# A change to a kernel

A Trainium2 kernel in raw Bass. Each change is traced through the code before it is run; then its result is given, and at the end why.

## The inputs

From the reference program:

~~~python
kernel_name = 'mk_conv_seq_d1_conv_nhwc512_r2_ec8667'
_drawn_inputs = setup_inputs
def setup_inputs(seed: int=0):
    np.random.seed(seed)
    _w = jnp.asarray
    def _rec_inputs():
        import jax
        import jax.numpy as jnp
        _gk = jax.random.key(seed)
        x = -0.000125 + 0.9999 * jax.random.normal(jax.random.fold_in(_gk, 1), (16, 32, 32, 256), jnp.float32)
        return x
    x = _rec_inputs()
    def _L0_conv_setup():
        import jax, jax.numpy as jnp
        import numpy as np
        C = 256
        def _maxpool2x2(x):
            B, H, W, Cc = x.shape
            return x.reshape(B, H // 2, 2, W // 2, 2, Cc).max(axis=(2, 4))
        key = jax.random.key(seed)
        ks = jax.random.split(key, 6)
        x = jax.random.normal(ks[0], (16, 32, 32, C), dtype=jnp.float32)
        s = lambda k, i, o: jax.random.normal(k, (i, o), dtype=jnp.float32) / np.sqrt(i)
        W_theta = s(ks[1], C, C // 8)
        W_phi = s(ks[2], C, C // 8)
        W_g = s(ks[3], C, C // 2)
        W_o = s(ks[4], C // 2, C)
        gamma = jnp.float32(0.7)
        return {'x': x, 'W_theta': W_theta, 'W_phi': W_phi, 'W_g': W_g, 'W_o': W_o, 'gamma': gamma}
    _L0_conv_all = _L0_conv_setup()
    _L0_conv_in = {k: v for k, v in _L0_conv_all.items() if k in ('W_theta', 'W_phi', 'W_g', 'W_o', 'gamma')}
    del _L0_conv_all
    return {'x': x, 'L0_conv_W_theta': _L0_conv_in['W_theta'], 'L0_conv_W_phi': _L0_conv_in['W_phi'], 'L0_conv_W_g': _L0_conv_in['W_g'], 'L0_conv_W_o': _L0_conv_in['W_o'], 'L0_conv_gamma': _L0_conv_in['gamma']}
def setup_inputs(seed=0):
    import zlib
    import numpy as np
    out = dict(_drawn_inputs(seed))
    spreads = {}
    factors = {}
    for name, (base, spread) in spreads.items():
        noise = np.random.default_rng([zlib.crc32(name.encode()), seed]).standard_normal(out[name].shape)
        drawn = base * np.exp(spread * noise) if base else spread * noise
        out[name] = jnp.asarray(drawn.astype(out[name].dtype))
    for name, factor in factors.items():
        out[name] = (out[name] * factor).astype(out[name].dtype)
    return out
~~~

## The kernel

This version passes the check below.

~~~python
import concourse.bass as bass
from concourse import mybir
from contextlib import ExitStack
B, H, W, C = 16, 32, 32, 256
P = 128
DK = C // 8
DV = C // 2
Q = H * W
NK = Q // 4
WIN = 4
TILES = Q // P
CC = C // P
KC = NK // P
HALF = Q // 2
HT = TILES // 2
THETA = 3 * DK
STACK = THETA + 2
GW = C + 2
PROJ = P + DV
WARM = 8
def nonlocal_block(nc, xt, xn, w_proj, w_out, out):
    f32, f32r = mybir.dt.float32, mybir.dt.float32r
    ALU = mybir.AluOpType
    ACT = mybir.ActivationFunctionType
    AX = mybir.AxisListType
    ctx = ExitStack()
    with ctx:
        def sb(name, shape, dt=f32):
            return ctx.enter_context(nc.sbuf_tensor(name, shape, dt))
        def bank(name):
            return ctx.enter_context(nc.psum_tensor(name, [P, HALF], f32))
        def sem(name):
            return ctx.enter_context(nc.semaphore(name))
        ident = sb("ident", [P, P])
        w_sb = sb("w_sb", [P, CC, PROJ])
        w_hi, w_lo = sb("w_hi", [P, CC, PROJ], f32r), sb("w_lo", [P, CC, PROJ], f32r)
        wo_sb, w_og = sb("wo_sb", [P, C + 1]), sb("w_og", [P, C])
        wo_hi, wo_lo = sb("wo_hi", [P, C], f32r), sb("wo_lo", [P, C], f32r)
        x_t = sb("x_t", [P, 2, 2, CC, HALF])
        x_hi, x_lo = sb("x_hi", [P, 2, 2, CC, HALF], f32r), sb("x_lo", [P, 2, 2, CC, HALF], f32r)
        x_n = sb("x_n", [P, 2, 2, HT, C])
        y_sb = sb("y_sb", [P, 2, HT, C])
        theta = sb("theta", [P, 3, Q], f32r)
        phi = sb("phi", [P, 3, NK], f32r)
        g_max = sb("g_max", [P, NK])
        g_hi, g_lo = sb("g_hi", [P, NK], f32r), sb("g_lo", [P, NK], f32r)
        G_hi, G_lo = sb("G_hi", [P, 3, KC, GW], f32r), sb("G_lo", [P, 3, KC, GW], f32r)
        neg_parts = sb("neg_parts", [P, P])
        neg_hi, neg_lo = sb("neg_hi", [TILES, P], f32r), sb("neg_lo", [TILES, P], f32r)
        e_sb = sb("e_sb", [P, 4, HALF])
        e_hi, e_lo = sb("e_hi", [P, 2, 4, HALF], f32r), sb("e_lo", [P, 2, 4, HALF], f32r)
        r_sum = sb("r_sum", [P, TILES])
        proj = [bank("proj0"), bank("proj1")]
        score = [bank("score0"), bank("score1")]
        shift = [bank("shift0"), bank("shift1")]
        outb = [bank("out0"), bank("out1")]
        neg_bank = score[1]
        phi_max = outb[1][THETA:P, 0:NK]
        LAST = B - 1
        def value_bank(i, h):
            return shift[h] if i == 0 else proj[h]
        def mix_bank(i):
            return outb[0] if i < 2 else proj[0] if i == LAST else score[0]
        def out_bank(i, t):
            if i >= LAST - 1:
                return (outb[0], outb[1], shift[0], shift[1])[t % 4]
            return shift[t - 2] if t in (2, 3) else outb[t % 2]
        def shift_bank(i, n):
            if i == LAST:
                return (score[0], score[1], proj[1], score[0])[n]
            return shift[n % 2]
        w_in, wo_in, warm_ready = sem("w_in"), sem("wo_in"), sem("warm_ready")
        x0_in = sem("x0_in")
        xt_in = [[sem(f"xt_in{s}{h}") for h in range(2)] for s in range(2)]
        xn_in = [[sem(f"xn_in{s}{h}") for h in range(2)] for s in range(2)]
        neg_in = [sem(f"neg_in{s}") for s in range(3)]
        y_out = [sem(f"y_out{h}") for h in range(2)]
        fixed_ready, ident_zero, ident_ready = sem("fixed_ready"), sem("ident_zero"), sem("ident_ready")
        w_hi_ready, w_lo_ready = sem("w_hi_ready"), sem("w_lo_ready")
        wog_ready, wo_hi_ready, wo_lo_ready = sem("wog_ready"), sem("wo_hi_ready"), sem("wo_lo_ready")
        x0_hi_ready = [sem(f"x0_hi_ready{c}") for c in range(CC)]
        x0_lo_ready = sem("x0_lo_ready")
        x_hi_ready, x_lo_ready = sem("x_hi_ready"), sem("x_lo_ready")
        tp_ready, g_ready = sem("tp_ready"), sem("g_ready")
        theta_hi_ready, theta_lo_ready = sem("theta_hi_ready"), sem("theta_lo_ready")
        phi_pooled, phi_hi_ready, phi_lo_ready = sem("phi_pooled"), sem("phi_hi_ready"), sem("phi_lo_ready")
        g_pooled, g_hi_ready, g_lo_ready = sem("g_pooled"), sem("g_hi_ready"), sem("g_lo_ready")
        G_ready, G_hi_ready, G_lo_ready = sem("G_ready"), sem("G_hi_ready"), sem("G_lo_ready")
        score_ready, max_ready = sem("score_ready"), sem("max_ready")
        neg_hi_ready, neg_lo_ready = sem("neg_hi_ready"), sem("neg_lo_ready")
        neg_turned = sem("neg_turned")
        shifted_ready, e_ready, e_lo_ready = sem("shifted_ready"), sem("e_ready"), sem("e_lo_ready")
        out_ready, r_ready, y_ready = sem("out_ready"), sem("r_ready"), sem("y_ready")
        block = ctx.enter_context(nc.Block())
        def loads(i):
            return 16 * (i // 2 + 1)
        def loads_t(i, h):
            return loads(i) - 16 if i % 2 == 0 and h == 0 else loads(i)
        def neg_loads(i):
            return 32 * (i // 3 + 1)
        def max_row(i, r):
            return theta[THETA + r:THETA + r + 1, i % 3, :].bitcast(f32).rearrange("r (t n) -> r t n", t=TILES)
        def real(i):
            return 0 <= i < B
        @block.sync
        def _(sp):
            def load_t(i, h):
                if i >= 2:
                    sp.wait_ge(x_lo_ready, 2 * (i - 2) + h + 1)
                sp.dma_start(x_t[:, i % 2, h], xt[i, h]).then_inc(xt_in[i % 2][h], 16)
            def load_n(i, h):
                if i >= 2:
                    sp.wait_ge(y_ready, TILES * (i - 2) + HT * h + HT)
                sp.dma_start(x_n[:, i % 2, h], xn[i, h]).then_inc(xn_in[i % 2][h], 16)
            def max_into_stack(i):
                sp.wait_ge(neg_lo_ready, i + 1)
                sp.dma_start(max_row(i, 1), neg_lo[:, :].bitcast(f32)).then_inc(neg_in[i % 3], 16)
            def store(i, h):
                sp.wait_ge(y_ready, TILES * i + HT * h + HT)
                sp.dma_start(out[i, h], y_sb[:, h]).then_inc(y_out[h], 16)
            sp.dma_start(w_sb[:, :, :], w_proj).then_inc(w_in, 16)
            sp.dma_start(x_t[:, 0, 0], xt[0, 0]).then_inc(x0_in, 16)
            load_t(0, 1)
            sp.dma_start(wo_sb[:, :], w_out).then_inc(wo_in, 16)
            for i in (1, 2):
                for h in range(2):
                    load_t(i, h)
            for h in range(2):
                load_n(0, h)
            for h in range(2):
                load_t(3, h)
            max_into_stack(0)
            for s in range(2, LAST):
                a, b, d = s, s - 1, s - 2
                max_into_stack(b)
                for h in range(2):
                    if a + 2 < B:
                        load_t(a + 2, h)
                store(d, 0)
                for h in range(2):
                    load_n(b, h)
                store(d, 1)
            max_into_stack(LAST - 1)
            for h in range(2):
                load_n(LAST - 1, h)
            store(LAST - 2, 0)
            load_n(LAST, 0)
            max_into_stack(LAST)
            store(LAST - 2, 1)
            load_n(LAST, 1)
            store(LAST - 1, 0)
            store(LAST - 1, 1)
            store(LAST, 0)
            sp.wait_ge(y_ready, TILES * LAST + 6)
            sp.dma_start(out[LAST, 1, :, 0:2, :], y_sb[:, 1, 0:2, :]).then_inc(y_out[1], 16)
            sp.wait_ge(y_ready, TILES * LAST + 8)
            sp.dma_start(out[LAST, 1, :, 3:4, :], y_sb[:, 1, 3:4, :]).then_inc(y_out[1], 16)
            sp.wait_ge(y_out[0], 16 * B)
            sp.wait_ge(y_out[1], 16 * (B + 2))
        @block.tensor
        def _(pe):
            def first_project():
                for n, c in ((0, 0), (1, 0), (0, 1), (1, 1), (2, 1), (2, 0)):
                    if n == 0:
                        pe.wait_ge(x0_hi_ready[c], 1)
                        pe.wait_ge(w_hi_ready, 1)
                    elif n == 1:
                        pe.wait_ge(w_lo_ready, 1)
                    else:
                        pe.wait_ge(x0_lo_ready, 2 - c)
                    w, x = ((w_hi, x_hi), (w_lo, x_hi), (w_hi, x_lo))[n]
                    last = nc.tensor.matmul(proj[0][:, :], w[:, c, 0:P], x[:, 0, 0, c, :],
                                            start=(n == 0 and c == 0), stop=(n == 2 and c == 0))
                last.then_inc(tp_ready, 1)
            def project(i, h, cols, bank_, done):
                for c in range(CC):
                    for n, (w, x) in enumerate(((w_hi, x_hi), (w_lo, x_hi), (w_hi, x_lo))):
                        last = nc.tensor.matmul(bank_[:, :], w[:, c, cols:cols + P], x[:, i % 2, h, c, :],
                                                start=(c == 0 and n == 0), stop=(c == CC - 1 and n == 2))
                last.then_inc(done, 1)
            def theta_phi(i, h):
                if i == 1:
                    pe.wait_ge(theta_lo_ready, h + 1)
                    pe.wait_ge(phi_pooled, h + 1)
                elif i > 1:
                    pe.wait_ge(g_pooled, 2 * (i - 1) + h + 1)
                if i == 0:
                    pe.wait_ge(x0_lo_ready, CC + 1)
                else:
                    pe.wait_ge(x_lo_ready, 2 * i + h + 1)
                project(i, h, 0, proj[h], tp_ready)
            def values(i, h):
                if i > 0:
                    pe.wait_ge(theta_lo_ready, 2 * i + h + 1)
                    pe.wait_ge(phi_pooled, 2 * i + h + 1)
                project(i, h, P, value_bank(i, h), g_ready)
            def scores(i, n):
                if n == 0:
                    pe.wait_ge(theta_lo_ready, 2 * i + 2)
                    pe.wait_ge(phi_lo_ready, i + 1)
                    if i == 1 or i == LAST:
                        pe.wait_ge(max_ready, 4 * (i - 1) + 3)
                    elif i > 1:
                        pe.wait_ge(G_lo_ready, i + 1)
                elif n == 1:
                    if i > 0:
                        pe.wait_ge(neg_lo_ready, i)
                else:
                    pe.wait_ge(max_ready, 4 * i + n - 1)
                for k in range(2):
                    t = 2 * n + k
                    last = nc.tensor.matmul(score[n % 2][:, NK * k:NK * (k + 1)],
                                            theta[0:THETA, i % 3, P * t:P * (t + 1)], phi[0:THETA, i % 3, :],
                                            start=(k == 0), stop=True, skip_group_check=True)
                last.then_inc(score_ready, 1)
            def turn_max(i):
                if i == 0:
                    pe.wait_ge(ident_ready, 1)
                    pe.wait_ge(fixed_ready, 4)
                pe.wait_ge(max_ready, 4 * i + 4)
                nc.tensor.transpose(neg_bank[:, 0:P], neg_parts[:, :], ident[:, :]).then_inc(neg_turned, 1)
            def mix(i):
                if i == 0:
                    pe.wait_ge(wo_lo_ready, 1)
                elif i == 1:
                    pe.wait_ge(G_lo_ready, 1)
                elif i == LAST:
                    pe.wait_ge(g_pooled, 2 * i + 1)
                else:
                    pe.wait_ge(max_ready, 4 * (i - 1) + 3)
                pe.wait_ge(g_hi_ready, i + 1)
                pe.wait_ge(g_lo_ready, i + 1)
                n = 0
                for k in range(KC):
                    cells = slice(P * k, P * (k + 1))
                    for g, w in ((g_hi, wo_hi), (g_hi, wo_lo), (g_lo, wo_hi)):
                        last = nc.tensor.matmul(mix_bank(i)[:, C * k:C * (k + 1)], g[:, cells], w[:, :],
                                                start=(n == 0), stop=(n % 3 == 2), skip_group_check=True)
                        n += 1
                last.then_inc(G_ready, 1)
            def shifted(i, n):
                h, k = divmod(n, KC)
                if n == 0:
                    pe.wait_ge(neg_in[i % 3], neg_loads(i))
                if i == LAST:
                    if n == 0:
                        pe.wait_ge(max_ready, 4 * i + 3)
                    elif n == 1:
                        pe.wait_ge(neg_lo_ready, i + 1)
                    elif n == 2:
                        pe.wait_ge(g_pooled, 2 * i + 2)
                    else:
                        pe.wait_ge(e_ready, 4 * i + 1)
                elif n >= 2:
                    pe.wait_ge(e_ready, 4 * i + n - 1)
                elif i > 0:
                    pe.wait_ge(y_ready, TILES * (i - 1) + 2 + n + 1)
                else:
                    pe.wait_ge(g_pooled, n + 1)
                nc.tensor.matmul(shift_bank(i, n)[:, :], phi[0:STACK, i % 3, P * k:P * (k + 1)],
                                 theta[0:STACK, i % 3, HALF * h:HALF * (h + 1)],
                                 start=True, stop=True).then_inc(shifted_ready, 1)
            def output(i, t):
                h, w = divmod(t, HT)
                if t == 0:
                    pe.wait_ge(G_lo_ready, max(i + 1, 2))
                if t == 1 and real(i + 2):
                    pe.wait_ge(phi_lo_ready, i + 3)
                if i == LAST:
                    pe.wait_ge(y_ready, TILES * i + t - 4 + 1)
                elif t < 2:
                    if i > 0:
                        pe.wait_ge(y_ready, TILES * (i - 1) + 6 + t + 1)
                elif t < 4:
                    pe.wait_ge(e_ready, 4 * i + t + 1)
                elif i == LAST - 1:
                    pe.wait_ge(y_ready, TILES * i + t - 4 + 1)
                else:
                    pe.wait_ge(y_ready, TILES * i + (t - 4 if t < 6 else t - 2) + 1)
                cells = slice(P * w, P * (w + 1))
                n = 0
                for k in range(KC):
                    if w == 0:
                        pe.wait_ge(e_ready, 4 * i + KC * h + k + 1)
                    for e, G in ((e_hi, G_hi), (e_hi, G_lo), (e_lo, G_hi)):
                        if w == 0 and e is e_lo:
                            pe.wait_ge(e_lo_ready, 4 * i + KC * h + k + 1)
                        last = nc.tensor.matmul(out_bank(i, t)[:, 0:GW], e[:, i % 2, KC * h + k, cells], G[:, i % 3, k, :],
                                                start=(n == 0), stop=(n == 3 * KC - 1))
                        n += 1
                last.then_inc(out_ready, 1)
            def outputs(i, ts):
                for t in ts:
                    output(i, t)
            pe.wait_ge(warm_ready, 1)
            for n in range(WARM):
                nc.tensor.matmul(score[0][:, :], e_lo[:, 1, 3, 0:P], e_lo[:, 1, 3, :], start=True, stop=True)
            first_project()
            values(0, 0)
            theta_phi(0, 1)
            values(0, 1)
            scores(0, 0)
            scores(0, 1)
            theta_phi(1, 0)
            scores(0, 2)
            scores(0, 3)
            theta_phi(1, 1)
            values(1, 0)
            turn_max(0)
            mix(0)
            values(1, 1)
            theta_phi(2, 0)
            shifted(0, 0)
            scores(1, 0)
            shifted(0, 1)
            theta_phi(2, 1)
            mix(1)
            scores(1, 1)
            shifted(0, 2)
            values(2, 0)
            scores(1, 2)
            shifted(0, 3)
            values(2, 1)
            scores(1, 3)
            for s in range(2, B):
                a, b, d = s, s - 1, s - 2
                if s > 2:
                    for h in range(2):
                        theta_phi(a, h)
                        scores(b, h)
                        shifted(d, 2 + h)
                    for h in range(2):
                        values(a, h)
                        scores(b, 2 + h)
                if a < LAST:
                    outputs(d, (0, 1, 2))
                    turn_max(b)
                    outputs(d, (3, 4))
                    mix(a)
                    output(d, 5)
                    shifted(b, 0)
                    shifted(b, 1)
                    outputs(d, (6, 7))
            outputs(LAST - 2, (0, 1))
            turn_max(LAST - 1)
            scores(LAST, 0)
            outputs(LAST - 2, (2, 3))
            scores(LAST, 1)
            output(LAST - 2, 4)
            shifted(LAST - 1, 0)
            shifted(LAST - 1, 1)
            output(LAST - 2, 5)
            scores(LAST, 2)
            shifted(LAST - 1, 2)
            scores(LAST, 3)
            outputs(LAST - 2, (6, 7))
            shifted(LAST - 1, 3)
            turn_max(LAST)
            outputs(LAST - 1, (0, 1, 2, 3))
            shifted(LAST, 0)
            shifted(LAST, 1)
            shifted(LAST, 2)
            mix(LAST)
            output(LAST - 1, 4)
            shifted(LAST, 3)
            outputs(LAST - 1, (5, 6, 7))
            outputs(LAST, range(TILES))
        @block.scalar
        def _(act):
            def x_high(i, h):
                act.wait_ge(xt_in[i % 2][h], loads_t(i, h))
                if i >= 2:
                    act.wait_ge(g_ready, 2 * (i - 2) + h + 1)
                nc.scalar.copy(x_hi[:, i % 2, h], x_t[:, i % 2, h]).then_inc(x_hi_ready, 1)
            def first_x_high(c):
                act.wait_ge(x0_in, 16)
                nc.scalar.copy(x_hi[:, 0, 0, c, :], x_t[:, 0, 0, c, :]).then_inc(x0_hi_ready[c], 1)
            def theta_high(i, h):
                act.wait_ge(tp_ready, 2 * i + h + 1)
                nc.scalar.copy(theta[0:THETA, i % 3, HALF * h:HALF * (h + 1)],
                               proj[h][0:THETA, :]).then_inc(theta_hi_ready, 1)
            def phi_high(i):
                act.wait_ge(phi_pooled, 2 * i + 2)
                nc.scalar.copy(phi[0:DK, i % 3, :], phi_max)
                nc.scalar.copy(phi[DK:2 * DK, i % 3, :], phi_max).then_inc(phi_hi_ready, 1)
            def g_high(i):
                act.wait_ge(g_pooled, 2 * i + 2)
                if i > 0:
                    act.wait_ge(G_ready, i)
                nc.scalar.copy(g_hi[:, :], g_max[:, :]).then_inc(g_hi_ready, 1)
            def neg_high(i):
                act.wait_ge(neg_turned, i + 1)
                if i > 0:
                    act.wait_ge(neg_in[(i - 1) % 3], neg_loads(i - 1))
                nc.scalar.copy(neg_hi[:, :], neg_bank[0:TILES, 0:P]).then_inc(neg_hi_ready, 1)
                act.wait_ge(neg_hi_ready, i + 1)
                act.dma_start(max_row(i, 0), neg_hi[:, :].bitcast(f32)).then_inc(neg_in[i % 3], 16)
            def G_high(i):
                act.wait_ge(G_ready, i + 1)
                nc.scalar.copy(G_hi[:, i % 3, :, 0:C],
                               mix_bank(i)[:, :].rearrange("p (k c) -> p k c", k=KC)).then_inc(G_hi_ready, 1)
            def exps(i, n):
                h = n // KC
                act.wait_ge(shifted_ready, 4 * i + n + 1)
                if i >= 2:
                    act.wait_ge(out_ready, TILES * (i - 2) + HT * h + HT)
                nc.scalar.activation(e_hi[:, i % 2, n, :], shift_bank(i, n)[:, :], ACT.Exp)
                if i > 0:
                    act.wait_ge(e_lo_ready, 4 * (i - 1) + n + 1)
                nc.scalar.activation(e_sb[:, n, :], shift_bank(i, n)[:, :], ACT.Exp).then_inc(e_ready, 1)
            first_x_high(0)
            x_high(0, 1)
            theta_high(0, 0)
            act.wait_ge(wog_ready, 1)
            nc.scalar.copy(wo_hi[:, :], w_og[:, :]).then_inc(wo_hi_ready, 1)
            x_high(1, 0)
            x_high(1, 1)
            theta_high(0, 1)
            phi_high(0)
            theta_high(1, 0)
            g_high(0)
            x_high(2, 0)
            theta_high(1, 1)
            x_high(2, 1)
            neg_high(0)
            phi_high(1)
            G_high(0)
            g_high(1)
            theta_high(2, 0)
            exps(0, 0)
            exps(0, 1)
            theta_high(2, 1)
            G_high(1)
            phi_high(2)
            exps(0, 2)
            exps(0, 3)
            for s in range(2, B):
                a, b, d = s, s - 1, s - 2
                if s > 2:
                    for h in range(2):
                        theta_high(a, h)
                        exps(d, 2 + h)
                    phi_high(a)
                if a < LAST:
                    x_high(a + 1, 0)
                    x_high(a + 1, 1)
                if a < LAST:
                    g_high(a)
                neg_high(b)
                if a < LAST:
                    G_high(a)
                exps(b, 0)
                exps(b, 1)
            exps(LAST - 1, 2)
            neg_high(LAST)
            exps(LAST - 1, 3)
            g_high(LAST)
            exps(LAST, 0)
            exps(LAST, 1)
            G_high(LAST)
            exps(LAST, 2)
            exps(LAST, 3)
            act.wait_ge(y_ready, TILES * LAST + 7)
            act.dma_start(out[LAST, 1, :, 2:3, :], y_sb[:, 1, 2:3, :]).then_inc(y_out[1], 16)
        @block.gpsimd
        def _(pool):
            nc.gpsimd.memset(e_lo[:, 1, 3, :].bitcast(f32), 0.0).then_inc(warm_ready, 1)
            nc.gpsimd.memset(ident[:, :], 0.0).then_inc(ident_zero, 1)
            pool.wait_ge(ident_zero, 1)
            nc.gpsimd.affine_select(out=ident[:, :], in_=ident[:, :], compare_op=ALU.not_equal, fill=1.0,
                                    base=0, pattern=[[-1, P]], channel_multiplier=1).then_inc(ident_ready, 1)
            def x_low(i, h):
                pool.wait_ge(x_hi_ready, 2 * i + h)
                nc.gpsimd.tensor_tensor(x_lo[:, i % 2, h], x_t[:, i % 2, h], x_hi[:, i % 2, h].bitcast(f32),
                                        ALU.subtract).then_inc(x_lo_ready, 1)
            def e_low(i, n):
                pool.wait_ge(e_ready, 4 * i + n + 1)
                nc.gpsimd.tensor_tensor(e_lo[:, i % 2, n, :], e_sb[:, n, :], e_hi[:, i % 2, n, :].bitcast(f32),
                                        ALU.subtract).then_inc(e_lo_ready, 1)
            def g_low(i):
                pool.wait_ge(g_hi_ready, i + 1)
                nc.gpsimd.tensor_tensor(g_lo[:, :], g_max[:, :], g_hi[:, :].bitcast(f32),
                                        ALU.subtract).then_inc(g_lo_ready, 1)
            pool.wait_ge(wo_in, 16)
            nc.gpsimd.tensor_scalar(w_og[:, :], wo_sb[:, 0:C], wo_sb[:, C:C + 1], None, ALU.mult).then_inc(wog_ready, 1)
            pool.wait_ge(wo_hi_ready, 1)
            nc.gpsimd.tensor_tensor(wo_lo[:, :], w_og[:, :], wo_hi[:, :].bitcast(f32),
                                    ALU.subtract).then_inc(wo_lo_ready, 1)
            pool.wait_ge(x0_lo_ready, CC + 1)
            nc.gpsimd.sem_inc(x_lo_ready, 2)
            x_low(1, 0)
            x_low(1, 1)
            g_low(0)
            x_low(2, 0)
            x_low(2, 1)
            g_low(1)
            e_low(0, 0)
            e_low(0, 1)
            for s in range(2, B):
                a, b, d = s, s - 1, s - 2
                e_low(d, 2)
                e_low(d, 3)
                if a < LAST:
                    x_low(a + 1, 0)
                    g_low(a)
                    x_low(a + 1, 1)
                e_low(b, 0)
                e_low(b, 1)
            e_low(LAST - 1, 2)
            e_low(LAST - 1, 3)
            g_low(LAST)
            for n in range(4):
                e_low(LAST, n)
        @block.vector
        def _(dve):
            v = nc.vector
            def phi_pool(i, h):
                dve.wait_ge(tp_ready, 2 * i + h + 1)
                if h == 0 and i >= 3:
                    dve.wait_ge(y_ready, TILES * (i - 3) + TILES)
                v.tensor_reduce(phi_max[:, P * h:P * (h + 1)], proj[h][THETA:P, :].rearrange("p (w n) -> p n w", w=WIN),
                                AX.X, ALU.max).then_inc(phi_pooled, 1)
            def theta_low(i, h):
                rows, pixels = slice(DK, 2 * DK), slice(HALF * h, HALF * (h + 1))
                dve.wait_ge(theta_hi_ready, 2 * i + h + 1)
                v.tensor_tensor(theta[rows, i % 3, pixels], proj[h][rows, :], theta[rows, i % 3, pixels].bitcast(f32),
                                ALU.subtract).then_inc(theta_lo_ready, 1)
            def phi_low(i):
                dve.wait_ge(phi_hi_ready, i + 1)
                v.tensor_tensor(phi[2 * DK:THETA, i % 3, :], phi_max, phi[0:DK, i % 3, :].bitcast(f32),
                                ALU.subtract).then_inc(phi_lo_ready, 1)
            def g_pool(i, h):
                dve.wait_ge(g_ready, 2 * i + h + 1)
                if i > 0:
                    dve.wait_ge(g_lo_ready, i)
                v.tensor_reduce(g_max[:, P * h:P * (h + 1)], value_bank(i, h)[:, :].rearrange("p (w n) -> p n w", w=WIN),
                                AX.X, ALU.max).then_inc(g_pooled, 1)
            def maxima(i, n):
                dve.wait_ge(score_ready, 4 * i + n + 1)
                if n == 0 and i > 0:
                    dve.wait_ge(neg_turned, i)
                v.tensor_reduce(neg_parts[:, 2 * n:2 * n + 2], score[n % 2][:, :].rearrange("p (t k) -> p t k", t=2),
                                AX.X, ALU.max, negate=True).then_inc(max_ready, 1)
            def neg_low(i):
                dve.wait_ge(neg_hi_ready, i + 1)
                if i > 0:
                    dve.wait_ge(neg_in[(i - 1) % 3], neg_loads(i - 1))
                v.tensor_tensor(neg_lo[:, :], neg_bank[0:TILES, 0:P], neg_hi[:, :].bitcast(f32),
                                ALU.subtract).then_inc(neg_lo_ready, 1)
            def G_low(i):
                dve.wait_ge(G_hi_ready, i + 1)
                v.tensor_tensor(G_lo[:, i % 3, :, 0:C], mix_bank(i)[:, :].rearrange("p (k c) -> p k c", k=KC),
                                G_hi[:, i % 3, :, 0:C].bitcast(f32), ALU.subtract).then_inc(G_lo_ready, 1)
            def reciprocal(i, t):
                dve.wait_ge(out_ready, TILES * i + t + 1)
                v.reciprocal(r_sum[:, t:t + 1], out_bank(i, t)[:, C:C + 1]).then_inc(r_ready, 1)
            def finish(i, t):
                h, w = divmod(t, HT)
                if w == 0:
                    dve.wait_ge(xn_in[i % 2][h], loads(i))
                    if i > 0:
                        dve.wait_ge(y_out[h], 16 * i)
                dve.wait_ge(r_ready, TILES * i + t + 1)
                v.scalar_tensor_tensor(y_sb[:, h, w, :], out_bank(i, t)[:, 0:C], r_sum[:, t:t + 1],
                                       x_n[:, i % 2, h, w, :], ALU.mult, ALU.add).then_inc(y_ready, 1)
            v.memset(neg_parts[:, :], 0.0).then_inc(fixed_ready, 1)
            v.memset(phi[THETA:STACK, :, :].bitcast(f32), 1.0).then_inc(fixed_ready, 1)
            v.memset(G_hi[:, :, :, C:GW].bitcast(f32), 1.0).then_inc(fixed_ready, 1)
            v.memset(G_lo[:, :, :, C:GW].bitcast(f32), 0.0).then_inc(fixed_ready, 1)
            dve.wait_ge(w_in, 16)
            v.tensor_copy(w_hi[:, :, :], w_sb[:, :, :]).then_inc(w_hi_ready, 1)
            dve.wait_ge(w_hi_ready, 1)
            v.tensor_tensor(w_lo[:, :, :], w_sb[:, :, :], w_hi[:, :, :].bitcast(f32),
                            ALU.subtract).then_inc(w_lo_ready, 1)
            dve.wait_ge(x0_in, 16)
            v.tensor_copy(x_hi[:, 0, 0, 1, :], x_t[:, 0, 0, 1, :]).then_inc(x0_hi_ready[1], 1)
            for c in (1, 0):
                dve.wait_ge(x0_hi_ready[c], 1)
                v.tensor_tensor(x_lo[:, 0, 0, c, :], x_t[:, 0, 0, c, :], x_hi[:, 0, 0, c, :].bitcast(f32),
                                ALU.subtract).then_inc(x0_lo_ready, 1)
            def finishes(i, ts):
                for t in ts:
                    reciprocal(i, t)
                    finish(i, t)
            phi_pool(0, 0)
            dve.wait_ge(x_hi_ready, 1)
            v.tensor_tensor(x_lo[:, 0, 1], x_t[:, 0, 1], x_hi[:, 0, 1].bitcast(f32),
                            ALU.subtract).then_inc(x0_lo_ready, 1)
            theta_low(0, 0)
            g_pool(0, 0)
            phi_pool(0, 1)
            theta_low(0, 1)
            phi_low(0)
            g_pool(0, 1)
            maxima(0, 0)
            maxima(0, 1)
            phi_pool(1, 0)
            theta_low(1, 0)
            maxima(0, 2)
            maxima(0, 3)
            phi_pool(1, 1)
            theta_low(1, 1)
            neg_low(0)
            phi_low(1)
            g_pool(1, 0)
            G_low(0)
            g_pool(1, 1)
            phi_pool(2, 0)
            theta_low(2, 0)
            maxima(1, 0)
            phi_pool(2, 1)
            theta_low(2, 1)
            G_low(1)
            phi_low(2)
            maxima(1, 1)
            g_pool(2, 0)
            maxima(1, 2)
            g_pool(2, 1)
            maxima(1, 3)
            for s in range(2, B):
                a, b, d = s, s - 1, s - 2
                if s > 2:
                    for h in range(2):
                        phi_pool(a, h)
                        theta_low(a, h)
                        maxima(b, h)
                    phi_low(a)
                    g_pool(a, 0)
                    maxima(b, 2)
                    if a < LAST:
                        g_pool(a, 1)
                    maxima(b, 3)
                if a < LAST:
                    finishes(d, (0, 1))
                    neg_low(b)
                    finishes(d, (2, 3, 4, 5))
                    G_low(a)
                    finishes(d, (6, 7))
            finishes(LAST - 2, (0,))
            neg_low(LAST - 1)
            maxima(LAST, 0)
            finishes(LAST - 2, (1,))
            maxima(LAST, 1)
            finishes(LAST - 2, (2, 3, 4, 5))
            maxima(LAST, 2)
            maxima(LAST, 3)
            finishes(LAST - 2, (6,))
            neg_low(LAST)
            finishes(LAST - 2, (7,))
            g_pool(LAST, 1)
            finishes(LAST - 1, (0, 1, 2, 3, 4))
            G_low(LAST)
            finishes(LAST - 1, (5, 6, 7))
            finishes(LAST, range(TILES))
_INS = ["x", "L0_conv_W_theta", "L0_conv_W_phi", "L0_conv_W_g", "L0_conv_W_o", "L0_conv_gamma"]
def kernel(**inputs):
    import numpy as _np
    import concourse.bacc as _bacc
    from concourse import mybir as _mybir
    from concourse.bass_utils import run_bass_kernel_spmd as _run
    nc = _bacc.Bacc("TRN2", target_bir_lowering=False, num_devices=1)
    x, w_t, w_p, w_g, w_o, gamma = (_np.asarray(inputs[name]) for name in _INS)
    cells = x.reshape(B, 2, 8, 2, 16, 2, C)
    laid = {
        "in_xt": cells.transpose(0, 1, 6, 3, 5, 4, 2).reshape(B, 2, CC, P, HALF).transpose(0, 1, 3, 2, 4),
        "in_xn": cells.transpose(0, 1, 4, 2, 3, 5, 6).reshape(B, 2, P, HT, C),
        "in_w_proj": _np.concatenate([w_t, w_t, w_t, w_p, w_g], axis=1).reshape(CC, P, PROJ).transpose(1, 0, 2),
        "in_w_out": _np.concatenate([w_o, _np.broadcast_to(_np.reshape(gamma, (1, 1)), (P, 1))], axis=1),
    }
    arrays, args = {}, []
    for name, a in laid.items():
        arrays[name] = _np.ascontiguousarray(a)
        args.append(nc.dram_tensor(name, a.shape, _mybir.dt.from_np(a.dtype), kind="ExternalInput").ap())
    out = nc.dram_tensor("out", (B, 2, P, HT, C), _mybir.dt.float32, kind="ExternalOutput").ap()
    nonlocal_block(nc, *args, out)
    r = _run(nc, [arrays], core_ids=[0])
    y = r.results[0]["out"].reshape(B, 2, 16, 8, 2, 2, C).transpose(0, 1, 3, 4, 2, 5, 6)
    return y.reshape(B, H, W, C)
~~~

## The check

Each version is built for the chip and then run in the instruction-level simulator with its race detector on. The run must end, and the outputs must be finite and agree with the reference within bounds. A version can fail by a data race, a semaphore race, a deadlock, NaN or inf, wrong values, a read of memory that it has not written, or a refusal by the build. The simulator fills memory that was never written with NaN and refuses most reads of bytes that still belong to an earlier tile. The race detector takes semaphore waits and drains, with what follows from them, as order. Queue order serves between TensorE's matmuls and transposes, except in the row-tile case below; on another engine it does not order a compute instruction's write after an earlier compute instruction's read, whatever the distance. It also counts as data races, when nothing orders them, two engines on one PSUM bank and 32-partition quadrant, reads included; two matmuls from different row tiles of one tiling mode into one bank and quadrant; and two Pool instructions in which different Q7 cores both read or both write the same 16 partitions, the cores being counted from each operand's start partition. A wait on an engine's compute instruction covers its earlier compute instructions. Most reads of SBUF or PSUM bytes last written under another tensor's name are refused, padding included.

## Change 1, to the kernel above

~~~diff
--- before.py
+++ after.py
@@ -58,12 +58,14 @@
         phi_max = outb[1][THETA:P, 0:NK]
         LAST = B - 1
         def value_bank(i, h):
-            return shift[h] if i == 0 else proj[h]
+            return shift[h] if i < 2 else proj[h]
         def mix_bank(i):
             return outb[0] if i < 2 else proj[0] if i == LAST else score[0]
         def out_bank(i, t):
             if i >= LAST - 1:
                 return (outb[0], outb[1], shift[0], shift[1])[t % 4]
+            if i == LAST - 2:
+                return (outb[0], outb[1], proj[0])[t % 3]
             return shift[t - 2] if t in (2, 3) else outb[t % 2]
         def shift_bank(i, n):
             if i == LAST:
@@ -179,10 +181,10 @@
                                                 start=(c == 0 and n == 0), stop=(c == CC - 1 and n == 2))
                 last.then_inc(done, 1)
             def theta_phi(i, h):
-                if i == 1:
-                    pe.wait_ge(theta_lo_ready, h + 1)
-                    pe.wait_ge(phi_pooled, h + 1)
-                elif i > 1:
+                if i in (1, 2):
+                    pe.wait_ge(theta_lo_ready, 2 * (i - 1) + h + 1)
+                    pe.wait_ge(phi_pooled, 2 * (i - 1) + h + 1)
+                elif i > 2:
                     pe.wait_ge(g_pooled, 2 * (i - 1) + h + 1)
                 if i == 0:
                     pe.wait_ge(x0_lo_ready, CC + 1)
@@ -190,7 +192,9 @@
                     pe.wait_ge(x_lo_ready, 2 * i + h + 1)
                 project(i, h, 0, proj[h], tp_ready)
             def values(i, h):
-                if i > 0:
+                if i == 1:
+                    pe.wait_ge(g_pooled, h + 1)
+                elif i > 1:
                     pe.wait_ge(theta_lo_ready, 2 * i + h + 1)
                     pe.wait_ge(phi_pooled, 2 * i + h + 1)
                 project(i, h, P, value_bank(i, h), g_ready)
@@ -225,7 +229,7 @@
                 elif i == 1:
                     pe.wait_ge(G_lo_ready, 1)
                 elif i == LAST:
-                    pe.wait_ge(g_pooled, 2 * i + 1)
+                    pe.wait_ge(y_ready, TILES * (i - 2) + 6)
                 else:
                     pe.wait_ge(max_ready, 4 * (i - 1) + 3)
                 pe.wait_ge(g_hi_ready, i + 1)
@@ -253,10 +257,12 @@
                         pe.wait_ge(e_ready, 4 * i + 1)
                 elif n >= 2:
                     pe.wait_ge(e_ready, 4 * i + n - 1)
+                elif i == LAST - 1:
+                    pe.wait_ge(e_ready, 4 * (i - 1) + n + 3)
                 elif i > 0:
                     pe.wait_ge(y_ready, TILES * (i - 1) + 2 + n + 1)
                 else:
-                    pe.wait_ge(g_pooled, n + 1)
+                    pe.wait_ge(g_pooled, 2 + n + 1)
                 nc.tensor.matmul(shift_bank(i, n)[:, :], phi[0:STACK, i % 3, P * k:P * (k + 1)],
                                  theta[0:STACK, i % 3, HALF * h:HALF * (h + 1)],
                                  start=True, stop=True).then_inc(shifted_ready, 1)
@@ -271,6 +277,10 @@
                 elif t < 2:
                     if i > 0:
                         pe.wait_ge(y_ready, TILES * (i - 1) + 6 + t + 1)
+                elif i == LAST - 2 and t == 2:
+                    pe.wait_ge(g_pooled, 2 * LAST + 1)
+                elif i == LAST - 2:
+                    pe.wait_ge(y_ready, TILES * i + t - 3 + 1)
                 elif t < 4:
                     pe.wait_ge(e_ready, 4 * i + t + 1)
                 elif i == LAST - 1:
@@ -299,16 +309,16 @@
             values(0, 0)
             theta_phi(0, 1)
             values(0, 1)
+            theta_phi(1, 0)
             scores(0, 0)
             scores(0, 1)
-            theta_phi(1, 0)
+            values(1, 0)
             scores(0, 2)
             scores(0, 3)
             theta_phi(1, 1)
-            values(1, 0)
             turn_max(0)
+            values(1, 1)
             mix(0)
-            values(1, 1)
             theta_phi(2, 0)
             shifted(0, 0)
             scores(1, 0)
@@ -411,17 +421,17 @@
             first_x_high(0)
             x_high(0, 1)
             theta_high(0, 0)
+            x_high(1, 0)
             act.wait_ge(wog_ready, 1)
             nc.scalar.copy(wo_hi[:, :], w_og[:, :]).then_inc(wo_hi_ready, 1)
-            x_high(1, 0)
             x_high(1, 1)
             theta_high(0, 1)
             phi_high(0)
+            x_high(2, 0)
             theta_high(1, 0)
             g_high(0)
-            x_high(2, 0)
+            x_high(2, 1)
             theta_high(1, 1)
-            x_high(2, 1)
             neg_high(0)
             phi_high(1)
             G_high(0)
@@ -483,15 +493,15 @@
                                         ALU.subtract).then_inc(g_lo_ready, 1)
             pool.wait_ge(wo_in, 16)
             nc.gpsimd.tensor_scalar(w_og[:, :], wo_sb[:, 0:C], wo_sb[:, C:C + 1], None, ALU.mult).then_inc(wog_ready, 1)
-            pool.wait_ge(wo_hi_ready, 1)
-            nc.gpsimd.tensor_tensor(wo_lo[:, :], w_og[:, :], wo_hi[:, :].bitcast(f32),
-                                    ALU.subtract).then_inc(wo_lo_ready, 1)
             pool.wait_ge(x0_lo_ready, CC + 1)
             nc.gpsimd.sem_inc(x_lo_ready, 2)
             x_low(1, 0)
             x_low(1, 1)
+            pool.wait_ge(wo_hi_ready, 1)
+            nc.gpsimd.tensor_tensor(wo_lo[:, :], w_og[:, :], wo_hi[:, :].bitcast(f32),
+                                    ALU.subtract).then_inc(wo_lo_ready, 1)
+            x_low(2, 0)
             g_low(0)
-            x_low(2, 0)
             x_low(2, 1)
             g_low(1)
             e_low(0, 0)
@@ -518,6 +528,8 @@
                 dve.wait_ge(tp_ready, 2 * i + h + 1)
                 if h == 0 and i >= 3:
                     dve.wait_ge(y_ready, TILES * (i - 3) + TILES)
+                elif h == 0 and i == 1:
+                    dve.wait_ge(phi_lo_ready, i)
                 v.tensor_reduce(phi_max[:, P * h:P * (h + 1)], proj[h][THETA:P, :].rearrange("p (w n) -> p n w", w=WIN),
                                 AX.X, ALU.max).then_inc(phi_pooled, 1)
             def theta_low(i, h):
@@ -582,29 +594,29 @@
                 for t in ts:
                     reciprocal(i, t)
                     finish(i, t)
-            phi_pool(0, 0)
             dve.wait_ge(x_hi_ready, 1)
             v.tensor_tensor(x_lo[:, 0, 1], x_t[:, 0, 1], x_hi[:, 0, 1].bitcast(f32),
                             ALU.subtract).then_inc(x0_lo_ready, 1)
+            phi_pool(0, 0)
             theta_low(0, 0)
+            phi_pool(0, 1)
             g_pool(0, 0)
-            phi_pool(0, 1)
             theta_low(0, 1)
             phi_low(0)
             g_pool(0, 1)
+            phi_pool(1, 0)
             maxima(0, 0)
             maxima(0, 1)
-            phi_pool(1, 0)
-            theta_low(1, 0)
             maxima(0, 2)
             maxima(0, 3)
+            theta_low(1, 0)
             phi_pool(1, 1)
+            neg_low(0)
             theta_low(1, 1)
-            neg_low(0)
+            g_pool(1, 0)
             phi_low(1)
-            g_pool(1, 0)
+            g_pool(1, 1)
             G_low(0)
-            g_pool(1, 1)
             phi_pool(2, 0)
             theta_low(2, 0)
             maxima(1, 0)
@@ -631,18 +643,20 @@
                         g_pool(a, 1)
                     maxima(b, 3)
                 if a < LAST:
-                    finishes(d, (0, 1))
+                    finishes(d, (0,))
                     neg_low(b)
-                    finishes(d, (2, 3, 4, 5))
+                    finishes(d, (1, 2, 3, 4, 5))
                     G_low(a)
                     finishes(d, (6, 7))
             finishes(LAST - 2, (0,))
             neg_low(LAST - 1)
+            finishes(LAST - 2, (1,))
             maxima(LAST, 0)
-            finishes(LAST - 2, (1,))
+            finishes(LAST - 2, (2,))
             maxima(LAST, 1)
-            finishes(LAST - 2, (2, 3, 4, 5))
+            finishes(LAST - 2, (3, 4))
             maxima(LAST, 2)
+            finishes(LAST - 2, (5,))
             maxima(LAST, 3)
             finishes(LAST - 2, (6,))
             neg_low(LAST)
~~~

### Trace

1. The hunks in order.
 - `value_bank`: image 1's values move from `proj[h]` to `shift[h]`.
 - `out_bank`: image LAST-2=13 rotates over `outb[0]`, `outb[1]`, `proj[0]`.
 - `theta_phi`: for i=2 the `g_pooled` wait becomes `theta_lo_ready` and `phi_pooled` waits.
 - `values`: i=1 waits on `g_pooled`.
 - `mix(LAST)`: waits on `y_ready` instead of `g_pooled`.
 - `shifted`: new waits for i=14 and for i=0.
 - `output`: new waits for image 13.
 - PE prologue: `theta_phi(1,0)`, `values(1,0)` and `values(1,1)` move earlier.
 - ACT prologue: `x_high` calls move earlier.
 - Pool prologue: `wo_lo` moves after `x_low(1,1)`, and `x_low(2,0)` moves before `g_low(0)`.
 - `phi_pool`: a `phi_lo_ready` wait for i=1, h=0 only.
 - DVE prologue: reordered, notably `g_pool(1,0)` before `phi_low(1)`.
 - DVE loop and tail: `finishes` are split differently around `neg_low` and `maxima`.

2. Does `values(1,h)` collide in `shift[h]`? The bank's earlier reader is `g_pool(0,h)`. The wait is `pe.wait_ge(g_pooled, h + 1)`, so 1 for h=0 and 2 for h=1, which are exactly `g_pool(0,0)` and `g_pool(0,1)`. Next, `shifted(0,n)` writes `shift[n]` after `g_pooled` >= 3 or 4, that is `g_pool(1,0)` or `g_pool(1,1)`. The bank handover closes.

3. `theta_phi(1,0)` and `theta_phi(2,h)` rewrite `proj[h]`. For i=1, h=0 the waits are `theta_lo_ready` >= 1 and `phi_pooled` >= 1. For i=2 they are >= 3 and >= 4 on both semaphores. On DVE, `phi_pool` and `theta_low` still run in the order (0,0), (0,1), (1,0), (1,1), so these counts name image i-1. `theta_low` itself waited on `theta_hi_ready`, so ACT's read is covered. With image 1's values gone from `proj`, no other reader remains. The bank `proj[h]` is safe, but the old wait `g_pooled` >= 3 carried more than this bank; step 5 takes that up.

4. The new line in `phi_pool(1,0)`: `dve.wait_ge(phi_lo_ready, i)` is >= 1. `phi_max` is `outb[1][96:128, 0:256]`; its image 0 readers are ACT's `phi_high(0)` and DVE's `phi_low(0)`. `phi_low(0)` waited on `phi_hi_ready` >= 1, so one wait covers both reads. `phi_pool(1,1)` follows on the same queue with that order already established. Image 1 closes.

5. Who orders `phi_pool(2,0)`, which again writes `phi_max`, after `phi_low(1)`, which reads it? The branch `elif h == 0 and i == 1` does not apply to i=2, and i>=3 does not either. The only wait is `tp_ready` >= 5, which is `theta_phi(2,0)`.
 DVE order is now `g_pool(1,0)`, `phi_low(1)`, `g_pool(1,1)`, `G_low(0)`, `phi_pool(2,0)`. Both accesses are on DVE, and the check says that queue order there does not order a write after an earlier read. A semaphore chain is needed that starts at `phi_low(1)` or a later DVE instruction.

6. The chain through PE. Before `theta_phi(2,0)`, PE has waited on:
 - `theta_lo_ready` 3 (`theta_low(1,0)`) and `phi_pooled` 3 (`phi_pool(1,0)`);
 - `max_ready` 4, in `turn_max(0)`;
 - `g_pooled` 2, in `values(1,1)`;
 - `phi_lo_ready` 1, in `scores(0,0)`;
 - `x_lo_ready` 5, and `g_lo_ready` 1 and `g_hi_ready` 1 in `mix(0)`.
 Every DVE instruction named stands before `phi_low(1)`. `scores(1,0)`, with `phi_lo_ready` >= 2, and `shifted(0,0)`, with `g_pooled` >= 3, come after `theta_phi(2,0)` on PE. In the old code `theta_phi(2,0)` waited for `g_pooled` >= 3, and `g_pool(1,0)` stood after `phi_low(1)`, which gave the order. Both halves of that are gone.

7. The other waits DVE performs in between. `g_pool(1,1)` waits on `g_ready` 4 (`values(1,1)`, whose waits are listed above) and `g_lo_ready` 1. `G_low(0)` waits on `G_hi_ready` 1: ACT's `G_high(0)` follows `phi_high(1)`, which waited on `phi_pooled` 4, that is `phi_pool(1,1)`, again before `phi_low(1)`. ACT's `g_high(1)`, with `g_pooled` >= 4, comes after `G_high(0)`. Pool reaches `x_low(2,0)` and `g_low(0)` from `x_hi_ready` and `g_hi_ready`, neither of which depends on `phi_low(1)`. No chain exists. The read `phi_max` in `phi_low(1)` and the write `phi_max[:, 0:128]` in `phi_pool(2,0)` overlap on 32 partitions by 128 columns without order. The Trainium skill, on the Vector engine, describes the DRAIN as a start-to-start gap and not a data-visibility fence.

8. ACT's read in `phi_high(1)` is not part of this fault: `phi_low(1)` waits on `phi_hi_ready` >= 2 earlier in DVE's stream, so `phi_pool(2,0)` is ordered after it.

9. Do the prologue reorders lock up? `x_high(2,0)` needs `g_ready` 1 and the load issued after `x_lo_ready` 1, which Pool raises after `x0_lo_ready` 3, and that precedes `phi_pool(0,0)` on DVE. `g_low(0)` follows `x_low(2,0)`, which needs `x_hi_ready` 4, and `x_high(2,0)` precedes `g_high(0)` on ACT. `wo_lo` is finished before `mix(0)` by `wo_lo_ready`. Increment orders of `x_hi_ready`, `x_lo_ready`, `tp_ready` and `g_ready` stay as counted. No cycle appears.

10. The tail, image 13. `output(13,2)` enters `proj[0]` after `g_pooled` 31, that is `g_pool(15,0)`. For t=3..7 the wait 104+t-2 names the finish of tile t-3, the previous tenant of each bank. `mix(15)` takes `proj[0]` after `y_ready` 110, tile 5's finish. `output(14,0)` and `output(14,1)` wait for 111 and 112, tiles 6 and 7 in `outb[0]` and `outb[1]`. `shifted(14,n)` waits for `e_ready` 52+n+3, so `exps(13,2+n)`, the last reader of `shift[n]`. These close. On DVE, finish 2 now precedes `maxima(15,1)`, and PE's `output(13,2)` precedes `scores(15,1)`, so that order can proceed.

11. Ranking: one fault stands, the unordered reuse of `phi_max` between `phi_low(1)` and `phi_pool(2,0)`. It rests on missing semaphore order and is therefore present on every schedule. No deadlock or build refusal was found ahead of it. The race detector is expected to report a write after an unordered read on `outb[1]`.

Verdict before the run: it fails with a data race (chance of passing: 6 in 100).

### Result

The version failed with a data race.

~~~text
RaceCondition: Single-core race (core 0)
WRITE(out1) without proper synchronization with prior op READ(out1) which is DVE instruction #28, but this WRITE is only synchronized with DVE instructions through #24.
Prior Instruction I-3361 : DVE TensorTensor wait:S[phi_hi_ready]>=2 out=[dt.float32r@phi_set+49408:[[768, 32], [1, 256]]] in=[dt.float32@out1_set+49152:[[512, 32], [1, 256]], dt.float32@phi_set+256:[[768, 32], [1, 256]]] op=AluOpType.subtract  update:S[phi_lo_ready]++1
Current Instruction I-3368 : DVE TensorReduce wait:S[tp_ready]>=5 out=[dt.float32@out1_set+49152:[[512, 32], [1, 128]]] in=[dt.float32@proj0_set+49152:[[512, 32], [1, 128], [128, 4]]] op=AluOpType.max axis=AxisListType.X  update:S[phi_pooled]++1
~~~

## Trying a fix

Steps 5 to 7 found this: I-3361 is `phi_low(1)` reading out1, I-3368 is `phi_pool(2,0)`, waiting only on `tp_ready` >= 5. Its write needs `phi_lo_ready` >= 2, I-3361's own completion; extending the image 1 wait supplies exactly that and keeps the shorter `theta_phi(2,h)` waits.

~~~diff
--- before.py
+++ after.py
@@ -529,5 +529,5 @@
                 if h == 0 and i >= 3:
                     dve.wait_ge(y_ready, TILES * (i - 3) + TILES)
-                elif h == 0 and i == 1:
+                elif h == 0 and i in (1, 2):
                     dve.wait_ge(phi_lo_ready, i)
                 v.tensor_reduce(phi_max[:, P * h:P * (h + 1)], proj[h][THETA:P, :].rearrange("p (w n) -> p n w", w=WIN),
~~~

For i=2 the existing `dve.wait_ge(phi_lo_ready, i)` becomes a wait for 2, raised by `phi_low(1)`, which stands earlier on DVE, so no cycle arises. `phi_pool(2,1)` follows that wait. Image 3 and later keep the `y_ready` wait and the `g_pooled` chain. The remaining risk is a second fault in the reordered prologue or the tail bank rotation that the first race hid; the traced handovers there close. Chance of passing: 91 in 100.

The patched version passed the check.

The run confirms that the wait for `phi_lo_ready` >= 2 closes the race and that nothing hidden behind it fails the check; the patched version was not run on a chip. It cures the fault and keeps the change whole. It gives up only the freedom of `phi_pool(2,0)` to start before `phi_low(1)` completes. The same wait in `theta_phi(2,0)` would also serve, but would hold PE.

## Why change 1 failed

The rule comes from the check's text: on an engine other than TensorE, queue order does not order a compute instruction's write after an earlier compute instruction's read. Before the change, the `g_pooled` wait in `theta_phi(2,0)` protected `phi_max` through PE.

On a chip harm is unlikely (not run): the Trainium skill's page on PSUM calls VectorE's queue strict FIFO, and `g_pool(1,1)` and `G_low(0)` run between the two.

The trace in hindsight. The forecast was right. Step 5 decided it by asking who orders `phi_pool(2,0)` after `phi_low(1)` and finding that the new branch does not cover i=2. Steps 6 and 7 then showed that every chain stops earlier; the furthest point in step 7, `phi_pool(1,1)`, is exactly the #24 of the message, counting DVE instructions from 1. The patched version changes only that guard and passed, so the closings in steps 2, 3, 9 and 10 (bank handovers, prologue reorders, tail) stand as far as the simulator tests them.

To carry over. When a change replaces a semaphore wait, or moves an instruction that signals it, list every buffer which that wait protected indirectly, and check each image index against the new guards, including those between two branches.
